# A change to a kernel

A Trainium2 kernel in raw Bass. Each change is traced through the code before it is run; then its result is given, and at the end why.

## The inputs

From the reference program:

~~~python
kernel_name = 'mk_flamingo_gated_d1_seqx_r4_7100e9'
~~~

The reference program's inputs, by name, type and shape:

~~~text
x: float32 [32, 112, 256]
ctx_1024: float32 [32, 375, 256]
g_xattn: float32 [1]
g_ffn: float32 [1]
L0_xattn_wq: float32 [256, 256]
L0_xattn_bq: float32 [256]
L0_xattn_wk: float32 [256, 256]
L0_xattn_bk: float32 [256]
L0_xattn_wv: float32 [256, 256]
L0_xattn_bv: float32 [256]
L0_xattn_wo: float32 [256, 256]
L0_xattn_bo: float32 [256]
L0_ffn_router_w: float32 [256, 8]
L0_ffn_w1: float32 [256, 1024]
L0_ffn_b1: float32 [1024]
L0_ffn_w2: float32 [1024, 256]
L0_ffn_b2: float32 [256]
~~~

## The kernel

This version passes the check below.

~~~python
from contextlib import ExitStack
import concourse.bass as bass
from concourse import mybir
F32 = mybir.dt.float32
F32R = mybir.dt.float32r
ALU = mybir.AluOpType
ACT = mybir.ActivationFunctionType
AX = mybir.AxisListType
NB, SQ, D = 32, 112, 256
SK = 375
SKP = SK + 1
NH, DH = 16, 16
NPAIR = NH // 2
FF, NE = 1024, 8
GB = 4
NG = NB // GB
TOK = GB * SQ
DC = D // 128
FC = FF // 128
KC, KN = 3, SK // 3
SCALE = float(DH) ** -0.5
EPS = 1e-5
RING = 4
VW = DH + 1
def spread(head, rows, many):
    out = []
    for row in rows:
        out += row + ([("s", head)] if head < many else [])
        head += 1
    return out + [("s", h) for h in range(head, many)]
TRANSPOSED = [[("st", 0), ("st", 1)], [("st", 2), ("v", 2)], [("st", 3), ("st", 4)], [("pv", 0), ("st", 5)],
              [("st", 6), ("st", 7)], [("pv", 1), ("st", 8)], [("st", 9), ("st", 10)],
              [("pv", 2), ("st", 11)], [("pv", 3)], [("au", 0)]]
ORDER = [
    spread(0, [[], [("k", 0)], [("n1", 0), ("k", 1)], [("mt", 0)], [("v", 0)], [("n2", 0), ("v", 1)],
               [("wo", 0)]] + TRANSPOSED, NH),
] * 2 + [
    spread(0, [[], [("x2n", 0), ("k", 0)], [("n1", 0), ("x2t", 0)], [("mt", 0), ("k", 1)], [("x2t", 1), ("up", 0)],
               [("up", 1)], [("n2", 0), ("up", 2)], [("wo", 0), ("up", 3)], [("up", 4)], [("up", 5)],
               [("l1", 0), ("up", 6)], [("up", 7)], [("v", 0)], [("v", 1), ("xn", 0)]] + TRANSPOSED, NH),
    spread(0, [[], [("k", 0), ("xt", 0)], [("n1", 0), ("rt", 0), ("xt", 1)], [("mt", 0), ("q", 0), ("q", 1)],
               [("k", 1), ("rw", 0)], [("v", 0)], [("n2", 0), ("v", 1)], [("wo", 0), ("dn", 0)],
               [("dn", 1)], [("dn", 2)], [("dn", 3)]] + TRANSPOSED, NH),
]
P_USERS = ("k", "v", "wo", "up", "q", "dn")
P_OF = [{stage: n % 2 for n, stage in enumerate(x for x in order if x[0] in P_USERS)} for order in ORDER]
assert all(len(p) % 2 == 0 for p in P_OF)
class At:
    def __init__(self, it, k):
        self.it, self.k = it, k
        self.j = k % GB
        self.ring = k % RING
        self.par = k % 2
        self.gpar = (k // GB) % 2
        self.exists = not isinstance(it, int) or 0 <= k < NB
    def shift(self, d):
        return At(self.it, self.k + d)
    def count(self, per, off=0):
        return self.it * (8 * per) + self.k * per + off
    def group(self, per=1, off=0):
        return self.it * (2 * per) + (self.k // GB) * per + off
    def half(self, per, off=0):
        return self.it * (4 * per) + (self.k // 2) * per + off
def past(value):
    return not isinstance(value, int) or value > 0
def held(engine, passed, *waits):
    for s, v in waits:
        if past(v):
            engine.wait_ge(s, v)
            engine.sem_inc(passed, 1)
def build(nc, x, ctxT, g_xattn, g_ffn, wq, bq, wk, bk, wv, bv, wo, bo, wr, w1, b1, w2, b2, out):
    with ExitStack() as ctx:
        def sb(name, shape, dt=F32):
            return ctx.enter_context(nc.sbuf_tensor(name, shape, dt))
        def ps(name):
            return ctx.enter_context(nc.psum_tensor(name, [128, 512], F32))
        def sem(name):
            return ctx.enter_context(nc.semaphore(name))
        WQ = sb("WQ", [128, DC, D])
        WK = sb("WK", [128, DC, D])
        WV = sb("WV", [128, DC, D])
        WO = sb("WO", [128, DC, D])
        WR = sb("WR", [128, DC, NE])
        W1 = sb("W1", [128, DC, FF])
        W2 = sb("W2", [128, FC, D])
        BQ = sb("BQ", [128, DC])
        BK = sb("BK", [128, DC])
        B1 = sb("B1", [128, FC])
        BV = sb("BV", [KN, D])
        BO = sb("BO", [SQ, D])
        B2 = sb("B2", [SQ, D])
        GATE = sb("GATE", [128, 2])
        TG = sb("TG", [128, 2])
        IDENT = sb("IDENT", [128, 128])
        MHALF = sb("MHALF", [SQ, GB])
        X = sb("X", [SQ, 2, GB, D])
        CT = sb("CT", [128, 2, DC, SK])
        BST1 = sb("BST1", [SQ, GB, 6])
        MV1 = sb("MV1", [SQ, GB, 2])
        VE1 = sb("VE1", [SQ, GB])
        RSTD1 = sb("RSTD1", [SQ, GB])
        XN = sb("XN", [SQ, GB, D])
        XNT = sb("XNT", [128, DC, TOK])
        QHI = sb("QHI", [128, DC, TOK], F32R)
        QLO = sb("QLO", [128, DC, TOK], F32R)
        QS = sb("QS", [128, NH, RING * SQ], F32R)
        KHI = sb("KHI", [128, DC, SK], F32R)
        KLO = sb("KLO", [128, DC, SK], F32R)
        KS = sb("KS", [128, RING, NPAIR, SKP], F32R)
        VA = sb("VA", [KN, RING, KC, NH, VW])
        NEGM = sb("NEGM", [SQ, 2, NH])
        MHI = sb("MHI", [NH, SQ], F32R)
        MLO = sb("MLO", [NH, SQ], F32R)
        PT = sb("PT", [KN, KC, NH * SQ])
        AU = sb("AU", [128, TOK])
        RINV = sb("RINV", [SQ, 4, 4])
        AN = sb("AN", [SQ, 4, 4, DH])
        ANT = sb("ANT", [128, DC, SQ])
        X1 = sb("X1", [SQ, 2, GB, D])
        BST2 = sb("BST2", [SQ, GB, 6])
        MV2 = sb("MV2", [SQ, 2, GB, 2])
        VE2 = sb("VE2", [SQ, GB])
        RSTD2 = sb("RSTD2", [SQ, GB])
        X2N = sb("X2N", [SQ, GB, D])
        X2NT = sb("X2NT", [128, DC, TOK])
        HT = sb("HT", [128, FC, TOK])
        LG = sb("LG", [SQ, GB, NE])
        SORTED = sb("SORTED", [SQ, GB, NE])
        DIFF = sb("DIFF", [SQ, GB, NE])
        ER = sb("ER", [SQ, GB, NE])
        ZR = sb("ZR", [SQ, 4, GB])
        PR = sb("PR", [SQ, GB, 2])
        WN = sb("WN", [SQ, GB, 2])
        WS = sb("WS", [SQ, GB])
        WT = sb("WT", [SQ, GB])
        B2W = sb("B2W", [SQ, D])
        KD = nc.dram_tensor("k_parts", (2, 2, NPAIR, 32, SK), F32, kind="Internal").ap()
        QD = nc.dram_tensor("q_parts", (2, 2, DC, 4, DH, TOK), F32, kind="Internal").ap()
        S_BANK = [ps("S0"), ps("S1")]
        T_BANK = [ps("T0"), ps("T1")]
        P_BANK = [ps("P0"), ps("P1")]
        OT = ps("OT")
        TR = ps("TR")
        sp_passed = sem("sp_passed")
        dve_passed = sem("dve_passed")
        pool_passed = sem("pool_passed")
        w_loaded = sem("w_loaded")
        x_loaded = [sem("x_loaded0"), sem("x_loaded1")]
        ct_loaded = [sem("ct_loaded0"), sem("ct_loaded1")]
        pool_zeroed = sem("pool_zeroed")
        dve_zeroed = sem("dve_zeroed")
        tanh_done = sem("tanh_done")
        bo_done = sem("bo_done")
        ident_done = sem("ident_done")
        stats1_done = sem("stats1_done")
        mv1_done = sem("mv1_done")
        ve1_done = sem("ve1_done")
        rstd1_done = sem("rstd1_done")
        xn_done = sem("xn_done")
        xb_done = sem("xb_done")
        xt_ready = sem("xt_ready")
        xt_done = sem("xt_done")
        q_ready = sem("q_ready")
        qhi_done = sem("qhi_done")
        qlo_done = sem("qlo_done")
        qs_loaded = sem("qs_loaded")
        k_ready = sem("k_ready")
        khi_done = sem("khi_done")
        klo_done = sem("klo_done")
        ks_loaded = sem("ks_loaded")
        khi_stored = sem("khi_stored")
        klo_stored = sem("klo_stored")
        qhi_stored = sem("qhi_stored")
        qlo_stored = sem("qlo_stored")
        v_ready = sem("v_ready")
        v_done = sem("v_done")
        s_ready = sem("s_ready")
        max_done = sem("max_done")
        mt_ready = sem("mt_ready")
        mhi_done = sem("mhi_done")
        mlo_done = sem("mlo_done")
        m_loaded = sem("m_loaded")
        st_ready = sem("st_ready")
        exp_done = sem("exp_done")
        pv_done = sem("pv_done")
        au_done = sem("au_done")
        ot_turned = sem("ot_turned")
        rinv_done = sem("rinv_done")
        an_done = sem("an_done")
        an_turned = sem("an_turned")
        ant_done = sem("ant_done")
        wo_ready = sem("wo_ready")
        x1_done = sem("x1_done")
        stats2_done = sem("stats2_done")
        mv2_done = sem("mv2_done")
        ve2_done = sem("ve2_done")
        rstd2_done = sem("rstd2_done")
        x2n_done = sem("x2n_done")
        x2t_ready = sem("x2t_ready")
        x2t_done = sem("x2t_done")
        up_ready = sem("up_ready")
        gelu_done = sem("gelu_done")
        lg_ready = sem("lg_ready")
        lg_done = sem("lg_done")
        sort_done = sem("sort_done")
        diff_done = sem("diff_done")
        er_done = sem("er_done")
        zr_done = sem("zr_done")
        pr_done = sem("pr_done")
        wn_done = sem("wn_done")
        ws_done = sem("ws_done")
        wt_done = sem("wt_done")
        b2w_done = sem("b2w_done")
        x1b_done = sem("x1b_done")
        dn_ready = sem("dn_ready")
        y_done = sem("y_done")
        out_stored = sem("out_stored")
        QS_LOADS = 3 * 2
        N_WEIGHTS = 3 + 3 + 3 + 2 + 1 + 3
        block = ctx.enter_context(nc.Block())
        def run(engine, step, enter=None):
            for k in range(-2, GB):
                step(At(0, k))
            with engine.Fori(0, (NG - 2) // 2) as it:
                for k in range(GB, 3 * GB):
                    if enter and k % GB == 0:
                        enter(At(it, k))
                    step(At(it, k))
            for k in range(NB - GB, NB + GB):
                if enter and k == NB - GB:
                    enter(At(0, k))
                step(At(0, k))
        @block.sync
        def _(sp):
            for dst, src in ((WK, wk), (WV, wv), (WQ, wq)):
                sp.dma_start(dst[:, :, :], src.rearrange("(c p) n -> p c n", p=128)).then_inc(w_loaded, 16)
            sp.dma_start(CT[:, 0, :, :], ctxT[0].rearrange("p (c n) -> p c n", c=DC)).then_inc(ct_loaded[0], 16)
            sp.dma_start(X[:, 0, :, :], x[0:GB].rearrange("j q d -> q j d")).then_inc(x_loaded[0], 16)
            for dst, src in ((BQ, bq), (BK, bk), (B1, b1)):
                sp.dma_start(dst[:, :], src).then_inc(w_loaded, 16)
            for dst, src, n in ((BV, bv, KN), (BO, bo, SQ), (B2, b2, SQ)):
                sp.dma_start(dst[:, :], src.partition_broadcast(n)).then_inc(w_loaded, 16)
            for i, src in enumerate((g_xattn, g_ffn)):
                sp.dma_start(GATE[:, i:i + 1], src.partition_broadcast(128)).then_inc(w_loaded, 16)
            sp.dma_start(WO[:, :, :], wo.rearrange("(c p) n -> p c n", p=128)).then_inc(w_loaded, 16)
            sp.dma_start(WR[:, :, :], wr.rearrange("(c p) n -> p c n", p=128)).then_inc(w_loaded, 16)
            sp.dma_start(W1[:, :, :], w1.rearrange("(c p) n -> p c n", p=128)).then_inc(w_loaded, 16)
            sp.dma_start(W2[:, :, :], w2.rearrange("(c p) n -> p c n", p=128)).then_inc(w_loaded, 16)
            sp.wait_ge(pool_zeroed, 3)
            sp.wait_ge(dve_zeroed, 3)
            def at(first, n):
                return slice(first, first + n) if isinstance(first, int) else bass.ds(sp.snap(first), n)
            def stack_q(half):
                cols = slice(2 * half * SQ, 2 * (half + 1) * SQ)
                for row, part in ((0, 0), (1, 0), (2, 1)):
                    for hh in range(2):
                        at = 32 * row + DH * hh
                        sp.dma_start(QS[at:at + DH, hh:NH:2, cols].bitcast(F32),
                                     QD[part, hh, :, :, :, cols].rearrange("c p r n -> r (c p) n")
                                     ).then_inc(qs_loaded, 16)
            def step(b):
                nxt, prv = b.shift(1), b.shift(-1)
                if prv.exists:
                    cols = slice(prv.ring * SQ, (prv.ring + 1) * SQ)
                    held(sp, sp_passed, (mhi_done, prv.count(1, 1)))
                    sp.dma_start(QS[96:97, :, cols].bitcast(F32), MHI[:, :].bitcast(F32)).then_inc(m_loaded, 16)
                    held(sp, sp_passed, (mlo_done, prv.count(1, 1)))
                    sp.dma_start(QS[97:98, :, cols].bitcast(F32), MLO[:, :].bitcast(F32)).then_inc(m_loaded, 16)
                if nxt.exists:
                    held(sp, sp_passed, (ks_loaded, nxt.count(48, -48)), (khi_done, nxt.count(2, 2)))
                    sp.dma_start(KD[nxt.par, 0].rearrange("(c p) r n -> (p r) c n", c=DC),
                                 KHI[:, :, :].bitcast(F32)).then_inc(khi_stored, 16)
                    held(sp, sp_passed, (klo_done, nxt.count(2, 2)))
                    sp.dma_start(KD[nxt.par, 1].rearrange("(c p) r n -> (p r) c n", c=DC),
                                 KLO[:, :, :].bitcast(F32)).then_inc(klo_stored, 16)
                if b.j == 3 and nxt.exists:
                    held(sp, sp_passed, (qs_loaded, nxt.group(2 * QS_LOADS * 16)), (qhi_done, nxt.group(DC, DC)))
                    for hh in range(2):
                        sp.dma_start(QD[0, hh].rearrange("c p r n -> (p r) c n"),
                                     QHI[64 * hh:64 * hh + 64, :, :].bitcast(F32)).then_inc(qhi_stored, 16)
                    held(sp, sp_passed, (qlo_done, nxt.group(DC, DC)))
                    for hh in range(2):
                        sp.dma_start(QD[1, hh].rearrange("c p r n -> (p r) c n"),
                                     QLO[64 * hh:64 * hh + 64, :, :].bitcast(F32)).then_inc(qlo_stored, 16)
                if nxt.exists:
                    held(sp, sp_passed, (st_ready, nxt.count(12, -36)), (khi_stored, nxt.count(16, 16)))
                    for row in (0, 2):
                        sp.dma_start(KS[32 * row:32 * row + 32, nxt.ring, :, 0:SK].bitcast(F32),
                                     KD[nxt.par, 0].rearrange("g r n -> r g n")).then_inc(ks_loaded, 16)
                    held(sp, sp_passed, (klo_stored, nxt.count(16, 16)))
                    sp.dma_start(KS[32:64, nxt.ring, :, 0:SK].bitcast(F32),
                                 KD[nxt.par, 1].rearrange("g r n -> r g n")).then_inc(ks_loaded, 16)
                if b.j == 1 and b.exists:
                    held(sp, sp_passed, (st_ready, b.group(48)))
                    stack_q(1)
                if b.j == 3 and nxt.exists:
                    held(sp, sp_passed, (qhi_stored, nxt.group(32, 32)), (qlo_stored, nxt.group(32, 32)),
                         (st_ready, b.group(48, 24)))
                    stack_q(0)
                if b.shift(3).exists:
                    src = ctxT[at(b.count(1, 3), 1)].rearrange("o p (c n) -> (o p) c n", c=DC)
                    held(sp, sp_passed, (v_ready, nxt.count(3, 3)))
                    sp.dma_start(CT[:, nxt.par, :, :], src).then_inc(ct_loaded[nxt.par], 16)
                if b.j == 1 and b.exists and b.shift(GB).exists:
                    src = x[at(b.group(GB, GB), GB)].rearrange("j q d -> q j d")
                    held(sp, sp_passed, (x1_done, b.group(GB)))
                    sp.dma_start(X[:, 1 - b.gpar, :, :], src).then_inc(x_loaded[1 - b.gpar], 16)
                if b.j == 3 and b.shift(-GB).exists:
                    dst = out[at(b.group(GB, -GB), GB)].rearrange("j q d -> q j d")
                    held(sp, sp_passed, (y_done, b.group(GB, GB)))
                    sp.dma_start(dst, X1[:, 1 - b.gpar, :, :]).then_inc(out_stored, 16)
            run(sp, step)
            sp.wait_ge(out_stored, 16 * NG)
        @block.gpsimd
        def _(pool):
            pool.memset(QS[:, :, :].bitcast(F32), 0.0).then_inc(pool_zeroed, 1)
            pool.memset(VA[:, :, :, :, DH:VW], 1.0).then_inc(pool_zeroed, 1)
            pool.memset(MHALF[:, :], -0.5).then_inc(pool_zeroed, 1)
            pool.memset(IDENT[:, :], 0.0).then_inc(ident_done, 1)
            pool.wait_ge(ident_done, 1)
            pool.affine_select(out=IDENT[:, :], in_=IDENT[:, :], compare_op=ALU.not_equal, fill=1.0,
                               base=0, pattern=[[-1, 128]], channel_multiplier=1).then_inc(ident_done, 1)
            pool.wait_ge(tanh_done, 1)
            pool.wait_ge(w_loaded, 16 * N_WEIGHTS)
            pool.tensor_scalar(BO[:, :], BO[:, :], TG[0:SQ, 0:1], None, ALU.mult).then_inc(bo_done, 1)
            pool.wait_ge(pool_zeroed, 3)
            pool.wait_ge(bo_done, 1)
            def rstd(mv, ve, res, ve_sem, res_sem, n):
                pool.tensor_scalar(ve[:, :], mv[:, :, 1], EPS, None, ALU.add).then_inc(ve_sem, 1)
                pool.wait_ge(ve_sem, n)
                pool.tensor_tensor(res[:, :], ve[:, :], MHALF[:, :], ALU.pow).then_inc(res_sem, 1)
            def step(b):
                nxt, ng, pg = b.shift(1), b.shift(GB), b.shift(-GB)
                for op, _ in ORDER[b.j]:
                    if op == "l1" and ng.exists:
                        held(pool, pool_passed, (mv1_done, ng.group(GB, GB)))
                        rstd(MV1[:, :], VE1, RSTD1, ve1_done, rstd1_done, ng.group(1, 1))
                    if op == "x2n" and pg.exists:
                        held(pool, pool_passed, (mv2_done, pg.group(GB, GB)))
                        rstd(MV2[:, pg.gpar], VE2, RSTD2, ve2_done, rstd2_done, pg.group(1, 1))
                    if op == "rw" and pg.exists:
                        for t in range(GB):
                            held(pool, pool_passed, (wt_done, pg.group(1, 1)), (x1b_done, pg.group(GB, t)))
                            pool.tensor_scalar(B2W[:, :], B2[:, :], WT[:, t:t + 1], None, ALU.mult).then_inc(b2w_done, 1)
                            pool.wait_ge(b2w_done, pg.group(GB, t + 1))
                            pool.tensor_tensor(X1[:, pg.gpar, t, :], X1[:, pg.gpar, t, :], B2W[:, :],
                                               ALU.add).then_inc(x1b_done, 1)
                if b.j == 3 and nxt.exists:
                    pool.wait_ge(xn_done, nxt.group(GB, GB))
                    pool.tensor_tensor(X[:, nxt.gpar, :, :], X[:, nxt.gpar, :, :],
                                       BO[:, :].unsqueeze(1).to_broadcast([SQ, GB, D]), ALU.add).then_inc(xb_done, 1)
            run(pool, step)
        @block.scalar
        def _(act):
            act.wait_ge(w_loaded, 16 * N_WEIGHTS)
            act.activation(TG[:, :], GATE[:, :], ACT.Tanh).then_inc(tanh_done, 1)
            def step(b):
                nxt, prv, pp2 = b.shift(1), b.shift(-1), b.shift(-2)
                pg = b.shift(-GB)
                for stage in ORDER[b.j]:
                    op, i = stage
                    bank = P_BANK[P_OF[b.j].get(stage, 0)]
                    if op == "mt" and prv.exists:
                        act.wait_ge(mt_ready, prv.count(1, 1))
                        if past(prv.count(32)):
                            act.wait_ge(m_loaded, prv.count(32))
                        act.activation(MHI[:, :], TR[0:NH, 0:SQ], ACT.Copy).then_inc(mhi_done, 1)
                    if op == "k" and nxt.exists:
                        act.wait_ge(k_ready, nxt.count(2, i + 1))
                        if past(nxt.count(16)):
                            act.wait_ge(khi_stored, nxt.count(16))
                        act.activation(KHI[:, i, :], bank[:, 0:SK], ACT.Identity,
                                       bias=BK[:, i:i + 1]).then_inc(khi_done, 1)
                    if op == "xt" and nxt.exists:
                        act.wait_ge(xt_ready, nxt.group(DC, i + 1))
                        act.activation(XNT[:, i, :], TR[:, 0:TOK], ACT.Copy).then_inc(xt_done, 1)
                    if op == "q" and nxt.exists:
                        act.wait_ge(q_ready, nxt.group(DC, i + 1))
                        if past(nxt.group(32)):
                            act.wait_ge(qhi_stored, nxt.group(32))
                        act.activation(QHI[:, i, :], bank[:, 0:TOK], ACT.Identity,
                                       bias=BQ[:, i:i + 1]).then_inc(qhi_done, 1)
                    if op == "st" and prv.exists:
                        pp, k = i // KC, i % KC
                        act.wait_ge(st_ready, prv.count(12, i + 1))
                        if past(prv.count(4, pp - 3)):
                            act.wait_ge(pv_done, prv.count(4, pp - 3))
                        act.activation(PT[:, k, pp * 4 * SQ:(pp + 1) * 4 * SQ], T_BANK[i % 2][0:KN, 0:4 * SQ],
                                       ACT.Exp, scale=SCALE).then_inc(exp_done, 1)
                    if op == "au" and prv.exists:
                        act.wait_ge(pv_done, prv.count(4, 4))
                        if past(prv.count(1)):
                            act.wait_ge(ot_turned, prv.count(1))
                        act.activation(AU[:, :], OT[:, 0:TOK], ACT.Copy).then_inc(au_done, 1)
                    if op == "n2" and pp2.exists:
                        act.wait_ge(an_turned, pp2.count(1, 1))
                        if past(pp2.count(1)):
                            act.wait_ge(wo_ready, pp2.count(1))
                        act.activation(ANT[:, :, :], TR[:, 0:DC * SQ].rearrange("p (c q) -> p c q", c=DC),
                                       ACT.Copy).then_inc(ant_done, 1)
                    if op == "x2t" and pg.exists:
                        act.wait_ge(x2t_ready, pg.group(DC, i + 1))
                        act.activation(X2NT[:, i, :], TR[:, 0:TOK], ACT.Copy).then_inc(x2t_done, 1)
                    if op == "up" and pg.exists:
                        act.wait_ge(up_ready, pg.group(FC, i + 1))
                        if i == 0 and past(pg.group(GB)):
                            act.wait_ge(dn_ready, pg.group(GB))
                        act.activation(HT[:, i, :], bank[:, 0:TOK], ACT.Gelu_apprx_tanh,
                                       bias=B1[:, i:i + 1]).then_inc(gelu_done, 1)
                    if op == "rw" and pg.exists:
                        act.wait_ge(diff_done, pg.group(1, 1))
                        act.activation(ER[:, :, :], DIFF[:, :, :], ACT.Exp).then_inc(er_done, 1)
            run(act, step)
        @block.vector
        def _(dve):
            dve.memset(KS[:, :, :, :].bitcast(F32), 0.0).then_inc(dve_zeroed, 1)
            dve.wait_ge(dve_zeroed, 1)
            dve.memset(KS[96:98, :, :, :].bitcast(F32), 1.0).then_inc(dve_zeroed, 1)
            dve.memset(OT[:, :], 0.0).then_inc(dve_zeroed, 1)
            dve.memset(ZR[:, :, :], 0.0).then_inc(lg_done, 1)
            dve.memset(WT[:, :], 0.0).then_inc(y_done, GB)
            dve.wait_ge(lg_done, 1)
            dve.wait_ge(y_done, GB)
            dve.wait_ge(dve_zeroed, 3)
            dve.wait_ge(w_loaded, 16 * N_WEIGHTS)
            dve.wait_ge(tanh_done, 1)
            def step(b):
                nxt, prv, pp2 = b.shift(1), b.shift(-1), b.shift(-2)
                ng, pg = b.shift(GB), b.shift(-GB)
                for stage in ORDER[b.j]:
                    op, i = stage
                    bank = P_BANK[P_OF[b.j].get(stage, 0)]
                    if op == "mt" and prv.exists:
                        dve.wait_ge(mhi_done, prv.count(1, 1))
                        if past(prv.count(32)):
                            dve.wait_ge(m_loaded, prv.count(32))
                        dve.tensor_tensor(MLO[:, :], TR[0:NH, 0:SQ], MHI[:, :].bitcast(F32),
                                          ALU.subtract).then_inc(mlo_done, 1)
                    if op == "s" and b.exists:
                        dve.wait_ge(s_ready, b.count(16, i + 1))
                        if i == 0 and past(b.count(1, -1)):
                            dve.wait_ge(mt_ready, b.count(1, -1))
                        dve.tensor_reduce(NEGM[:, b.par, i:i + 1], S_BANK[i % 2][0:SQ, 0:SK], AX.X, ALU.max,
                                          negate=True).then_inc(max_done, 1)
                    if op == "k" and nxt.exists:
                        dve.wait_ge(khi_done, nxt.count(2, i + 1))
                        if past(nxt.count(16)):
                            dve.wait_ge(klo_stored, nxt.count(16))
                        dve.scalar_tensor_tensor(out=KLO[:, i, :], in0=bank[:, 0:SK], scalar=BK[:, i:i + 1],
                                                 in1=KHI[:, i, :].bitcast(F32), op0=ALU.add,
                                                 op1=ALU.subtract).then_inc(klo_done, 1)
                    if op == "q" and nxt.exists:
                        dve.wait_ge(qhi_done, nxt.group(DC, i + 1))
                        if past(nxt.group(32)):
                            dve.wait_ge(qlo_stored, nxt.group(32))
                        dve.scalar_tensor_tensor(out=QLO[:, i, :], in0=bank[:, 0:TOK],
                                                 scalar=BQ[:, i:i + 1], in1=QHI[:, i, :].bitcast(F32),
                                                 op0=ALU.add, op1=ALU.subtract).then_inc(qlo_done, 1)
                    if op == "v" and nxt.exists:
                        dve.wait_ge(v_ready, nxt.count(3, i + 1))
                        if i == 0 and past(nxt.count(4, -12)):
                            dve.wait_ge(pv_done, nxt.count(4, -12))
                        dve.tensor_tensor(VA[:, nxt.ring, i, :, 0:DH],
                                          bank[0:KN, 0:D].rearrange("p (h d) -> p h d", h=NH),
                                          BV[:, :].rearrange("p (h d) -> p h d", h=NH), ALU.add).then_inc(v_done, 1)
                    if op == "n1" and pp2.exists:
                        turned = TR[0:SQ, 0:512].rearrange("p (s j e) -> p s j e", s=4, j=4)
                        dve.wait_ge(ot_turned, pp2.count(1, 1))
                        dve.reciprocal(RINV[:, :, :], turned[:, :, :, DH]).then_inc(rinv_done, 1)
                        dve.wait_ge(rinv_done, pp2.count(1, 1))
                        if past(pp2.count(1)):
                            dve.wait_ge(an_turned, pp2.count(1))
                        dve.tensor_tensor(AN[:, :, :, :], turned[:, :, :, 0:DH],
                                          RINV[:, :, :].unsqueeze(3).to_broadcast([SQ, 4, 4, DH]),
                                          ALU.mult).then_inc(an_done, 1)
                    if op == "wo" and pp2.exists:
                        dve.wait_ge(wo_ready, pp2.count(1, 1))
                        dve.wait_ge(xb_done, pp2.group(1, 1))
                        if pp2.j == 0 and past(pp2.group(16, -16)):
                            dve.wait_ge(out_stored, pp2.group(16, -16))
                        x1 = X1[:, pp2.gpar, pp2.j, :]
                        dve.scalar_tensor_tensor(out=x1, in0=bank[0:SQ, 0:D], scalar=TG[0:SQ, 0:1],
                                                 in1=X[:, pp2.gpar, pp2.j, :], op0=ALU.mult,
                                                 op1=ALU.add).then_inc(x1_done, 1)
                        dve.wait_ge(x1_done, pp2.count(1, 1))
                        dve.bn_stats(BST2[:, pp2.j, :], x1).then_inc(stats2_done, 1)
                        held(dve, dve_passed, (stats2_done, pp2.count(1, 1)))
                        if pp2.j == 0:
                            held(dve, dve_passed, (x2n_done, pp2.group(GB, -GB)))
                        dve.bn_aggr(MV2[:, pp2.gpar, pp2.j, :], BST2[:, pp2.j, :]).then_inc(mv2_done, 1)
                    if op == "l1" and ng.exists:
                        dve.wait_ge(x_loaded[ng.gpar], b.it * 16 + (b.k // GB + 1) // 2 * 16 + 16)
                        for t in range(GB):
                            dve.bn_stats(BST1[:, t, :], X[:, ng.gpar, t, :]).then_inc(stats1_done, 1)
                        for t in range(GB):
                            held(dve, dve_passed, (stats1_done, ng.group(GB, t + 1)))
                            dve.bn_aggr(MV1[:, t, :], BST1[:, t, :]).then_inc(mv1_done, 1)
                    if op == "xn" and ng.exists:
                        dve.wait_ge(rstd1_done, ng.group(1, 1))
                        if past(ng.group(DC)):
                            dve.wait_ge(xt_ready, ng.group(DC))
                        for t in range(GB):
                            dve.tensor_scalar(XN[:, t, :], X[:, ng.gpar, t, :], MV1[:, t, 0:1], RSTD1[:, t:t + 1],
                                              ALU.subtract, ALU.mult).then_inc(xn_done, 1)
                    if op == "x2n" and pg.exists:
                        dve.wait_ge(rstd2_done, pg.group(1, 1))
                        if past(pg.group(DC)):
                            dve.wait_ge(x2t_ready, pg.group(DC))
                        for t in range(GB):
                            dve.tensor_scalar(X2N[:, t, :], X1[:, pg.gpar, t, :], MV2[:, pg.gpar, t, 0:1],
                                              RSTD2[:, t:t + 1], ALU.subtract, ALU.mult).then_inc(x2n_done, 1)
                    if op == "rt" and pg.exists:
                        dve.wait_ge(lg_ready, pg.group(1, 1))
                        dve.tensor_copy(LG[:, :, :], TR[0:SQ, 0:GB * NE].rearrange("p (t e) -> p t e", t=GB)
                                        ).then_inc(lg_done, 1)
                        held(dve, dve_passed, (lg_done, pg.group(1, 2)))
                        for t in range(GB):
                            dve.max(SORTED[:, t, :], LG[:, t, :]).then_inc(sort_done, 1)
                        dve.wait_ge(sort_done, pg.group(GB, GB))
                        dve.tensor_tensor(DIFF[:, :, :], SORTED[:, :, :], SORTED[:, :, 0:1].to_broadcast([SQ, GB, NE]),
                                          ALU.subtract).then_inc(diff_done, 1)
                    if op == "rw" and pg.exists:
                        n = pg.group(1, 1)
                        dve.wait_ge(er_done, n)
                        dve.tensor_reduce(ZR[:, 0, :], ER[:, :, :], AX.X, ALU.add).then_inc(zr_done, 1)
                        dve.wait_ge(zr_done, pg.group(4, 1))
                        dve.reciprocal(ZR[:, 1, :], ZR[:, 0, :]).then_inc(zr_done, 1)
                        dve.wait_ge(zr_done, pg.group(4, 2))
                        dve.tensor_tensor(PR[:, :, :], ER[:, :, 0:2], ZR[:, 1, :].unsqueeze(2).to_broadcast([SQ, GB, 2]),
                                          ALU.mult).then_inc(pr_done, 1)
                        dve.wait_ge(pr_done, n)
                        dve.tensor_reduce(ZR[:, 2, :], PR[:, :, :], AX.X, ALU.add).then_inc(zr_done, 1)
                        dve.wait_ge(zr_done, pg.group(4, 3))
                        dve.reciprocal(ZR[:, 3, :], ZR[:, 2, :]).then_inc(zr_done, 1)
                        dve.wait_ge(zr_done, pg.group(4, 4))
                        dve.tensor_tensor(WN[:, :, :], PR[:, :, :], ZR[:, 3, :].unsqueeze(2).to_broadcast([SQ, GB, 2]),
                                          ALU.mult).then_inc(wn_done, 1)
                        dve.wait_ge(wn_done, n)
                        dve.tensor_reduce(WS[:, :], WN[:, :, :], AX.X, ALU.add).then_inc(ws_done, 1)
                        dve.wait_ge(ws_done, n)
                        if past(pg.group(GB)):
                            dve.wait_ge(x1b_done, pg.group(GB))
                        dve.tensor_scalar(WT[:, :], WS[:, :], TG[0:SQ, 1:2], None, ALU.mult).then_inc(wt_done, 1)
                        dve.wait_ge(wt_done, n)
                    if op == "dn" and pg.exists:
                        dve.wait_ge(dn_ready, pg.group(GB, i + 1))
                        dve.wait_ge(x1b_done, pg.group(GB, i + 1))
                        y = X1[:, pg.gpar, i, :]
                        dve.scalar_tensor_tensor(out=y, in0=bank[0:SQ, 0:D], scalar=WT[:, i:i + 1],
                                                 in1=y, op0=ALU.mult, op1=ALU.add).then_inc(y_done, 1)
            run(dve, step)
        @block.tensor
        def _(pe):
            pe.wait_ge(w_loaded, 16 * N_WEIGHTS)
            pe.wait_ge(pool_zeroed, 3)
            pe.wait_ge(dve_zeroed, 3)
            pe.wait_ge(ident_done, 2)
            last = {0: [], 1: [], "TR": []}
            def take(bank, read_sem, value):
                for s, n in last[bank]:
                    pe.wait_ge(s, n)
                last[bank] = [(read_sem, value)]
            def enter(b):
                last[0] = last[1] = [(v_done, b.count(3, 3)), (qlo_done, b.group(DC, DC)), (y_done, b.group(GB))]
                last["TR"] = [(xt_done, b.group(DC, DC)), (lg_done, b.group(1)), (mlo_done, b.count(1, -1)),
                              (ant_done, b.count(1, -2))]
            def step(b):
                nxt, prv, pp2 = b.shift(1), b.shift(-1), b.shift(-2)
                pg = b.shift(-GB)
                for stage in ORDER[b.j]:
                    op, i = stage
                    p = P_OF[b.j].get(stage, 0)
                    if op == "mt" and prv.exists:
                        take("TR", mlo_done, prv.count(1, 1))
                        pe.wait_ge(max_done, prv.count(16, 16))
                        pe.transpose(TR[0:NH, 0:SQ], NEGM[:, prv.par, :], IDENT[0:SQ, 0:SQ]).then_inc(mt_ready, 1)
                    if op == "s" and b.exists:
                        if i == 0:
                            pe.wait_ge(ks_loaded, b.count(48, 48))
                            pe.wait_ge(qs_loaded, b.half(QS_LOADS * 16, QS_LOADS * 16))
                        if past(b.count(16, i - 1)):
                            pe.wait_ge(max_done, b.count(16, i - 1))
                        pe.matmul(S_BANK[i % 2][0:SQ, 0:SKP], QS[0:96, i, b.ring * SQ:(b.ring + 1) * SQ],
                                  KS[0:96, b.ring, i // 2, :], start=True, stop=True).then_inc(s_ready, 1)
                    if op == "st" and prv.exists:
                        pp, k = i // KC, i % KC
                        if i == 0:
                            pe.wait_ge(m_loaded, prv.count(32, 32))
                        if past(prv.count(12, i - 1)):
                            pe.wait_ge(exp_done, prv.count(12, i - 1))
                        for r in range(2):
                            pair = 2 * pp + r
                            mm = pe.matmul(T_BANK[i % 2][0:KN, r * 2 * SQ:(r + 1) * 2 * SQ],
                                           KS[0:98, prv.ring, pair, k * KN:(k + 1) * KN],
                                           QS[0:98, 2 * pair:2 * pair + 2, prv.ring * SQ:(prv.ring + 1) * SQ],
                                           start=True, stop=True)
                        mm.then_inc(st_ready, 1)
                    if op == "pv" and prv.exists:
                        if i == 0:
                            if past(prv.count(1)):
                                pe.wait_ge(au_done, prv.count(1))
                            pe.wait_ge(v_done, prv.count(3, 3))
                        pe.wait_ge(exp_done, prv.count(12, KC * (i + 1)))
                        for k in range(KC):
                            for j in range(4):
                                h = 4 * i + j
                                mm = pe.matmul(OT[32 * j:32 * j + VW, i * SQ:(i + 1) * SQ],
                                               VA[:, prv.ring, k, h, :], PT[:, k, h * SQ:(h + 1) * SQ],
                                               start=(k == 0), stop=(k == KC - 1))
                        mm.then_inc(pv_done, 1)
                    if op == "n1" and pp2.exists:
                        take("TR", an_done, pp2.count(1, 1))
                        pe.wait_ge(au_done, pp2.count(1, 1))
                        for s in range(4):
                            mm = pe.transpose(TR[0:SQ, s * 128:(s + 1) * 128], AU[:, s * SQ:(s + 1) * SQ],
                                              IDENT[:, :])
                        mm.then_inc(ot_turned, 1)
                    if op == "n2" and pp2.exists:
                        take("TR", ant_done, pp2.count(1, 1))
                        pe.wait_ge(an_done, pp2.count(1, 1))
                        for c in range(DC):
                            mm = pe.transpose(TR[:, c * SQ:(c + 1) * SQ],
                                              AN[:, 2 * c:2 * c + 2, :, :].rearrange("p s j d -> p (s j d)"),
                                              IDENT[0:SQ, 0:SQ])
                        mm.then_inc(an_turned, 1)
                    if op == "wo" and pp2.exists:
                        take(p, x1_done, pp2.count(1, 1))
                        pe.wait_ge(ant_done, pp2.count(1, 1))
                        for c in range(DC):
                            mm = pe.matmul(P_BANK[p][0:SQ, 0:D], ANT[:, c, :], WO[:, c, :],
                                           start=(c == 0), stop=(c == DC - 1))
                        mm.then_inc(wo_ready, 1)
                    if op == "k" and nxt.exists:
                        take(p, klo_done, nxt.count(2, i + 1))
                        if i == 0:
                            pe.wait_ge(ct_loaded[nxt.par], nxt.half(16, 16))
                        for kc in range(DC):
                            mm = pe.matmul(P_BANK[p][:, 0:SK], WK[:, kc, i * 128:(i + 1) * 128],
                                           CT[:, nxt.par, kc, :], start=(kc == 0), stop=(kc == DC - 1))
                        mm.then_inc(k_ready, 1)
                    if op == "v" and nxt.exists:
                        take(p, v_done, nxt.count(3, i + 1))
                        for kc in range(DC):
                            mm = pe.matmul(P_BANK[p][0:KN, 0:D], CT[:, nxt.par, kc, i * KN:(i + 1) * KN],
                                           WV[:, kc, :], start=(kc == 0), stop=(kc == DC - 1))
                        mm.then_inc(v_ready, 1)
                    if op == "xt" and nxt.exists:
                        take("TR", xt_done, nxt.group(DC, i + 1))
                        pe.wait_ge(xn_done, nxt.group(GB, GB))
                        for t in range(GB):
                            mm = pe.transpose(TR[:, t * SQ:(t + 1) * SQ], XN[:, t, i * 128:(i + 1) * 128],
                                              IDENT[0:SQ, 0:SQ])
                        mm.then_inc(xt_ready, 1)
                    if op == "q" and nxt.exists:
                        take(p, qlo_done, nxt.group(DC, i + 1))
                        pe.wait_ge(xt_done, nxt.group(DC, DC))
                        for kc in range(DC):
                            mm = pe.matmul(P_BANK[p][:, 0:TOK], WQ[:, kc, i * 128:(i + 1) * 128],
                                           XNT[:, kc, :], start=(kc == 0), stop=(kc == DC - 1))
                        mm.then_inc(q_ready, 1)
                    if op == "x2t" and pg.exists:
                        take("TR", x2t_done, pg.group(DC, i + 1))
                        pe.wait_ge(x2n_done, pg.group(GB, GB))
                        for t in range(GB):
                            mm = pe.transpose(TR[:, t * SQ:(t + 1) * SQ], X2N[:, t, i * 128:(i + 1) * 128],
                                              IDENT[0:SQ, 0:SQ])
                        mm.then_inc(x2t_ready, 1)
                    if op == "up" and pg.exists:
                        take(p, gelu_done, pg.group(FC, i + 1))
                        pe.wait_ge(x2t_done, pg.group(DC, DC))
                        for kc in range(DC):
                            mm = pe.matmul(P_BANK[p][:, 0:TOK], W1[:, kc, i * 128:(i + 1) * 128],
                                           X2NT[:, kc, :], start=(kc == 0), stop=(kc == DC - 1))
                        mm.then_inc(up_ready, 1)
                    if op == "rt" and pg.exists:
                        take("TR", lg_done, pg.group(1, 2))
                        for t in range(GB):
                            for kc in range(DC):
                                mm = pe.matmul(TR[0:SQ, t * NE:(t + 1) * NE], X2NT[:, kc, t * SQ:(t + 1) * SQ],
                                               WR[:, kc, :], start=(kc == 0), stop=(kc == DC - 1))
                        mm.then_inc(lg_ready, 1)
                    if op == "dn" and pg.exists:
                        take(p, y_done, pg.group(GB, i + 1 + GB))
                        pe.wait_ge(gelu_done, pg.group(FC, FC))
                        for kc in range(FC):
                            mm = pe.matmul(P_BANK[p][0:SQ, 0:D], HT[:, kc, i * SQ:(i + 1) * SQ],
                                           W2[:, kc, :], start=(kc == 0), stop=(kc == FC - 1))
                        mm.then_inc(dn_ready, 1)
            run(pe, step, enter)
def kernel(**inputs):
    import numpy as np
    import concourse.bacc as bacc
    from concourse.bass_utils import run_bass_kernel_spmd
    def columns(v):
        return np.ascontiguousarray(np.reshape(v, (-1, 128)).T)
    def heads_apart(w):
        return np.ascontiguousarray(w.reshape(-1, DC, 4, 2, DH).transpose(0, 1, 3, 2, 4).reshape(w.shape))
    given = {n: np.asarray(v) for n, v in inputs.items()}
    laid = {
        "x": given["x"],
        "ctxT": np.ascontiguousarray(
            given["ctx_1024"].reshape(NB, SK, DC, 128).transpose(0, 3, 2, 1).reshape(NB, 128, DC * SK)),
        "g_xattn": given["g_xattn"],
        "g_ffn": given["g_ffn"],
        "wq": heads_apart(given["L0_xattn_wq"]),
        "bq": columns(heads_apart(given["L0_xattn_bq"])),
        "wk": given["L0_xattn_wk"],
        "bk": columns(given["L0_xattn_bk"]),
        "wv": given["L0_xattn_wv"],
        "bv": given["L0_xattn_bv"],
        "wo": given["L0_xattn_wo"],
        "bo": given["L0_xattn_bo"],
        "wr": given["L0_ffn_router_w"],
        "w1": given["L0_ffn_w1"],
        "b1": columns(given["L0_ffn_b1"]),
        "w2": given["L0_ffn_w2"],
        "b2": given["L0_ffn_b2"],
    }
    nc = bacc.Bacc("TRN2", target_bir_lowering=False, num_devices=1, dynamic_dma_scratch_size=1024)
    aps = {n: nc.dram_tensor(f"in_{n}", v.shape, mybir.dt.from_np(v.dtype), kind="ExternalInput").ap()
           for n, v in laid.items()}
    out = nc.dram_tensor("out_y", (NB, SQ, D), F32, kind="ExternalOutput").ap()
    build(nc, out=out, **aps)
    r = run_bass_kernel_spmd(nc, [{f"in_{n}": v for n, v in laid.items()}], core_ids=[0])
    return r.results[0]["out_y"]
~~~

## The check

Each version is built for the chip and then run in the instruction-level simulator with its race detector on. The run must end, and the outputs must be finite and agree with the reference within bounds. A version can fail by a data race, a semaphore race, a deadlock, NaN or inf, wrong values, a read of memory that it has not written, or a refusal by the build. The simulator fills memory that was never written with NaN and refuses most reads of bytes that still belong to an earlier tile.

## Change 1, to the kernel above

~~~diff
--- before.py
+++ after.py
@@ -22,26 +22,24 @@
 EPS = 1e-5
 RING = 4
 VW = DH + 1
-def spread(head, rows, many):
-    out = []
-    for row in rows:
-        out += row + ([("s", head)] if head < many else [])
-        head += 1
-    return out + [("s", h) for h in range(head, many)]
-TRANSPOSED = [[("st", 0), ("st", 1)], [("st", 2), ("v", 2)], [("st", 3), ("st", 4)], [("pv", 0), ("st", 5)],
-              [("st", 6), ("st", 7)], [("pv", 1), ("st", 8)], [("st", 9), ("st", 10)],
-              [("pv", 2), ("st", 11)], [("pv", 3)], [("au", 0)]]
-ORDER = [
-    spread(0, [[], [("k", 0)], [("n1", 0), ("k", 1)], [("mt", 0)], [("v", 0)], [("n2", 0), ("v", 1)],
-               [("wo", 0)]] + TRANSPOSED, NH),
-] * 2 + [
-    spread(0, [[], [("x2n", 0), ("k", 0)], [("n1", 0), ("x2t", 0)], [("mt", 0), ("k", 1)], [("x2t", 1), ("up", 0)],
-               [("up", 1)], [("n2", 0), ("up", 2)], [("wo", 0), ("up", 3)], [("up", 4)], [("up", 5)],
-               [("l1", 0), ("up", 6)], [("up", 7)], [("v", 0)], [("v", 1), ("xn", 0)]] + TRANSPOSED, NH),
-    spread(0, [[], [("k", 0), ("xt", 0)], [("n1", 0), ("rt", 0), ("xt", 1)], [("mt", 0), ("q", 0), ("q", 1)],
-               [("k", 1), ("rw", 0)], [("v", 0)], [("n2", 0), ("v", 1)], [("wo", 0), ("dn", 0)],
-               [("dn", 1)], [("dn", 2)], [("dn", 3)]] + TRANSPOSED, NH),
-]
+def stages(text):
+    out, head = [], 0
+    for word in text.split():
+        name, _, i = word.partition(".")
+        if name == "s":
+            i, head = head, head + 1
+        out.append((name, int(i or 0)))
+    assert head == NH
+    return out
+LIGHT = """k.0 s mt s k.1 s n1 s v.0 s st.0 n2 s st.1 wo s st.2 v.1 s st.3 pv.0 s st.4 s st.5 s st.6 pv.1 s
+           st.7 s st.8 s st.9 pv.2 st.10 s st.11 s v.2 pv.3 au"""
+ORDER = [stages(text) for text in (
+    LIGHT,
+    LIGHT + " x2n",
+    """k.0 s mt s k.1 x2t.0 s up.0 n1 s x2t.1 up.1 s n2 up.2 s wo up.3 s up.4 s up.5 l1 s up.6 s up.7
+       v.0 s st.0 st.1 v.1 st.2 xn s st.3 st.4 pv.0 s st.5 st.6 s st.7 pv.1  st.8 s st.9 pv.2 st.10 s st.11 v.2 pv.3 au""",
+    """k.0 s mt s k.1 xt.0 s n1 q.0 xt.1 s n2 q.1 s rt wo s st.0 v.0 s st.1 rw dn.0 s st.2 v.1 s st.3 pv.0 s st.4 dn.1 s
+       st.5 st.6 pv.1 s st.7 dn.2 s st.8 s st.9 pv.2 s st.10 s st.11 dn.3 v.2 pv.3 au""")]
 P_USERS = ("k", "v", "wo", "up", "q", "dn")
 P_OF = [{stage: n % 2 for n, stage in enumerate(x for x in order if x[0] in P_USERS)} for order in ORDER]
 assert all(len(p) % 2 == 0 for p in P_OF)
~~~

### Trace

1. The diff has one hunk.
   - `spread` and `TRANSPOSED` are replaced by `stages`, a parser that numbers the `s` words itself and asserts `head == NH`.
   - `ORDER[0]` is now `LIGHT`, and `ORDER[1]` is `LIGHT + " x2n"`. `x2n` therefore moves from body j=2 to the end of body j=1 (X2N, RSTD2, x2n_done).
   - `ORDER[2]` is a new interleaving of k, x2t, up, n1, n2, wo, l1, v, xn, st, pv (banks TR, P0/P1, S, T, OT).
   - `ORDER[3]` is a new interleaving with xt, q, rt, rw, dn.
   - `P_OF` is recomputed from the new orders, which changes which P bank some users take. No engine body, shape or semaphore changes.

2. Parser. "k.0" partitions to name "k", i "0", giving ("k", 0). "mt" gives i "" and so 0. For "s", i takes head, and int(0 or 0) is 0, so the first is ("s", 0). The double space in the j=2 text is harmless under `split()`.
   - `s` words in LIGHT: one after each of k.0, mt, k.1, n1, v.0, n2, wo, v.1, pv.0, st.4, st.5, pv.1, st.7, st.8, st.10 and st.11. That is 16.
   - j=2 body: after k.0, mt, x2t.0, n1, up.1, up.2, up.3, up.4, l1, up.6, v.0, xn, pv.0, st.6, st.8 and st.10. That is 16.
   - j=3 body: after k.0, mt, xt.0, xt.1, q.1, wo, v.0, dn.0, v.1, pv.0, dn.1, pv.1, dn.2, st.8, pv.2 and st.10. That is 16.
   
   The assertion holds in all four orders.

3. P bank parity. Users in LIGHT: k, k, v, wo, v, v = 6. In j=2: those 6 plus 8 `up` = 14. In j=3: 6 plus 2 `q` plus 4 `dn` = 12. All are even, so the second assertion holds. In j=3 the sequence begins k.0→0, k.1→1, q.0→0, q.1→1.

4. Does `x2n` at the end of j=1 find its data? For k=5, pg.k=1 and the Pool waits `mv2_done` for `pg.group(GB, GB)` = 4. The fourth mv2 comes from `wo` with pp2.k=3, which runs at b.k=5, earlier in the same body. DVE then waits `rstd2_done` 1, which the Pool gives. The count is reachable, so this closes.

5. The first trips, in machine order. Every engine's `run` starts at k=-2.
   - At k=-2, j = (-2) % 4 = 2. nxt.k=-1 does not exist and neither do b, prv or pg. ng.k=2 exists, so only `l1` and `xn` act.
   - DVE waits `x_loaded[0]` for 0 + 0 + 16 = 16, which the first X load gives, then produces mv1_done 4.
   - The Pool makes rstd1_done 1, and DVE makes xn_done 4.
   - PE issues nothing in that body.
   
   Step -2 ends cleanly, with XN of group 0 written.

6. Step k=-1: j=3, nxt.k=0 exists; b, prv, pp2 and pg do not. The stages of `ORDER[3]` that act, in order, are k.0, k.1, xt.0, q.0, xt.1, q.1, v.0, v.1, v.2.
   - PE k.0: `take(0, klo_done, 1)` with an empty list, then `ct_loaded[0]` for 16, which the first CT load gives. k_ready becomes 1, ACT gives khi_done 1, and DVE gives klo_done 1.
   - PE k.1 on bank 1: likewise, klo_done 2.
   - PE xt.0: `take("TR", xt_done, 1)` with an empty list; `xn_done` 4 is satisfied. Four transposes give xt_ready 1, and ACT copies TR to XNT[:, 0] and gives xt_done 1.

7. Next on PE is q.0, before xt.1. Question: does q.0 need only the first half of XNT? The code reads `pe.wait_ge(xt_done, nxt.group(DC, DC))` with DC=2 and nxt.k=0, so the value is 0 + 0 + 2 = 2. The matmuls also read `XNT[:, kc, :]` for kc 0 and 1, so both halves really are contracted.

8. Who raises xt_done to 2? The only increment is in ACT's "xt" branch, `.then_inc(xt_done, 1)`, and its i=1 instance first does `act.wait_ge(xt_ready, 2)`. xt_ready 2 comes only from PE's xt.1, which stands after q.0 in PE's own stream. PE is blocked in the q.0 wait, which is its own instruction, so xt.1 is not reached.

9. Could ACT supply it some other way? ACT walks the same order: after xt.0 it reaches "q" i=0 and does `act.wait_ge(q_ready, 1)`. q_ready 1 comes only from PE's q.0. So ACT sits on q_ready 1 and PE on xt_done 2. DVE sits at q.0 on `qhi_done` 1, which ACT raises after q_ready. SP, in its k=-1 step (b.j==3), reaches `qhi_done` 2 and stays there. Could the PE queue reorder help? The Trainium skill's TensorE page allows only LDWEIGHTS to be pulled ahead of matmuls, and keeps MATMULs in program order. xt.1 consists of transposes, which are matmuls, so nothing moves it ahead of the wait. The cycle is closed on every schedule.

10. The old rows put ("xt", 1) in row 2 and ("q", 0), ("q", 1) in row 3, so both transposes preceded the first projection. The wait of 2 was reachable there, which fits the passing version.

11. The j=2 body has the same shape: `k.1 x2t.0 s up.0 n1 s x2t.1 up.1`. At k=6, pg.k=2, and PE's up.0 waits `x2t_done` for `pg.group(DC, DC)` = 2 while x2t.1 lies behind it. ACT would stop at up_ready 1. This is a second cycle, met much later; the run does not get that far.

12. Remaining places, briefly. v.2 now comes after st.11 and before pv.3. PE's pv.0 needs `v_done` for `prv.count(3, 3)`, from the body before, so it closes. In LIGHT, n1 precedes n2 with s and v.0 between them, and TR is guarded by `take`. In j=3, `rt` after n2 takes TR behind ant_done, and dn.0 follows rw, whose Pool and DVE parts do not depend on dn.

13. Does anything fail before step 7? Buffers touched by then include XN (written by DVE behind rstd1), KHI/KLO (ordered by khi_done and klo_done), XNT[:, 0] (written by ACT, not yet read), and X, updated by the Pool only after xn_done 4. KS and KD move behind khi_stored and klo_stored. No unordered access, unwritten read or refused operand appears in that prefix; instruction shapes are unchanged.

14. Weighing: the circular wait between PE's q.0 and its own later xt.1 is met in the second step of the prologue on every schedule, ahead of the x2t/up cycle. The forecast is a hang, with PE waiting on xt_done 2 at value 1, ACT on q_ready 1 and DVE on qhi_done 1.

Verdict before the run: it deadlocks (chance of passing: 2 in 100).

### Result

The version deadlocked.

~~~text
DeadlockException: Deadlock detected!
simulate(): machine quiescent with 21 timeline(s) still parked — deadlock:
  core 0 I-1014: parked on SemWait { wait: SyncWait { sync_type: semaphore, id: 121, ant_name: Some("q_ready"), wait_mode: sem_ge_imm, wait_value: Some(1), wait_reg: None }, receive_overhead_ns: 8 }
  core 0 I-2387: parked on SemWait { wait: SyncWait { sync_type: semaphore, id: 122, ant_name: Some("qhi_done"), wait_mode: sem_ge_imm, wait_value: Some(1), wait_reg: None }, receive_overhead_ns: 7 }
  core 0 I-4117: parked on SemWait { wait: SyncWait { sync_type: semaphore, id: 120, ant_name: Some("xt_done"), wait_mode: sem_ge_imm, wait_value: Some(2), wait_reg: None }, receive_overhead_ns: 29 }
[cut]
~~~

## Trying a fix

Steps 7 to 9 found this fault: I-4117 waits for `xt_done` 2, I-1014 for `q_ready` 1 and I-2387 for `qhi_done` 1. Both transposes must precede the first projection; the same slip with `x2t.1` and `up.0` (step 11) is mended too. The printed message is cut.

~~~diff
--- before.py
+++ after.py
@@ -37,7 +37,7 @@
     LIGHT,
     LIGHT + " x2n",
-    """k.0 s mt s k.1 x2t.0 s up.0 n1 s x2t.1 up.1 s n2 up.2 s wo up.3 s up.4 s up.5 l1 s up.6 s up.7
+    """k.0 s mt s k.1 x2t.0 s x2t.1 up.0 n1 s up.1 s n2 up.2 s wo up.3 s up.4 s up.5 l1 s up.6 s up.7
        v.0 s st.0 st.1 v.1 st.2 xn s st.3 st.4 pv.0 s st.5 st.6 s st.7 pv.1  st.8 s st.9 pv.2 st.10 s st.11 v.2 pv.3 au""",
-    """k.0 s mt s k.1 xt.0 s n1 q.0 xt.1 s n2 q.1 s rt wo s st.0 v.0 s st.1 rw dn.0 s st.2 v.1 s st.3 pv.0 s st.4 dn.1 s
+    """k.0 s mt s k.1 xt.0 s n1 xt.1 q.0 s n2 q.1 s rt wo s st.0 v.0 s st.1 rw dn.0 s st.2 v.1 s st.3 pv.0 s st.4 dn.1 s
        st.5 st.6 pv.1 s st.7 dn.2 s st.8 s st.9 pv.2 s st.10 s st.11 dn.3 v.2 pv.3 au""")]
 P_USERS = ("k", "v", "wo", "up", "q", "dn")
~~~

ACT now reaches `xt.1` and `x2t.1` before it waits for `q_ready` or `up_ready`, so both waits for two copies close. All `s` counts and P bank parities stay the same, and `take` guards the new TR neighbours. `s.0` still stands before `k.1`, which keeps the next `ks_loaded` increments behind the wait. The remaining risk is a race in the later bodies, such as the moved `x2n`, that the early hang hid; the counts recounted there close. Chance of passing: 88 in 100.

The patched version passed the check.

The run confirms that no wait is left unreachable and that the hidden later bodies, the moved `x2n` among them, close in the simulator; the patched version was not run on a chip. The patch cures the fault. It gives up the placing of `q.0` and `up.0` between the two halves, which their waits never allowed, and it also moves `x2t.1` ahead of `n1` and of one `s`. No run tested the change to the `up.0` line alone. The code shows another place: `ORDER[3]` could hold `q.0` back until after `xt.1` anywhere before `q.1`.

## Why change 1 failed

The deciding rule comes from the code: on each in-order stream, nothing that a wait's count depends on may stand behind that wait. The old rows protected both places: `("xt", 1)` stood one row before `("q", 0)`, and `("x2t", 1)` stood directly before `("up", 0)`. A chip would hang too: the Trainium skill's page on debugging hangs lists unsatisfiable semaphore waits as a cause.

The trace in hindsight. The forecast was right, and steps 7 to 9 decided it.

Step 12 is false in "from the body before": `v` fills `nxt`, so the `prv` values that pv.0 needs come from two bodies before. Its conclusion stands.

Step 13 is false in "KS and KD move behind khi_stored and klo_stored": the KD stores wait for `khi_done` and `klo_done` and themselves raise the stored semaphores. The KS loads stand after SP's `qhi_done` wait and are not reached.

Step 11's second cycle, `up.0` ahead of `x2t.1`, follows from the code but was not run; the patched version puts both x2t stages first.

To carry over. When a shared stage list is reordered, take each wait, above all one that asks for a whole group's count, such as `xt_done` at `nxt.group(DC, DC)`, and check that no instruction its count needs stands behind the wait in the same engine's stream, and that no other engine must first pass a wait which only a later instruction of that stream can satisfy. A wait on both halves cannot sit between the two halves on the in-order engine that feeds them.
